# Overlapping the last token pairs with the first expert duos: reordered tail on all engines, PSUM bank assignment of the first duos, and a longer result ring

A Trainium2 kernel in raw Bass, reviewed for correctness before it was run.

## The reference

~~~python
import numpy as np
import jax
import jax.numpy as jnp
def _softmax(x, axis=-1):
    return jax.nn.softmax(x, axis=axis)
def _gelu(x):
    return jax.nn.gelu(x, approximate=True)
def _silu(x):
    return jax.nn.silu(x)
def _sigmoid(x):
    return jax.nn.sigmoid(x)
def _layernorm(x, axis=-1, eps=1e-05):
    m = jnp.mean(x, axis=axis, keepdims=True)
    v = jnp.var(x, axis=axis, keepdims=True)
    return (x - m) / jnp.sqrt(v + eps)
def _scatter_add(tgt, idx, src, axis=0):
    return tgt.at[idx].add(src)
def _segment_sum(src, seg, n):
    return jax.ops.segment_sum(src, seg, n)
kernel_name = 'mk_early_fusion_d1_tok_img1024_r4_94a5b7'
def setup_inputs(seed: int=0):
    np.random.seed(seed)
    _w = jnp.asarray
    def _rec_inputs():
        import jax
        import jax.numpy as jnp
        _rk = jax.random.key(seed)
        x = -0.00016672 + 0.999947 * jax.random.normal(jax.random.fold_in(_rk, 1), (64, 3, 96, 96), jnp.float32)
        txt = 0.00180885 + 1.15405 * jax.random.normal(jax.random.fold_in(_rk, 2), (64, 77, 256), jnp.float32)
        return (x, txt)
    x, txt = _rec_inputs()
    def _L0_tok_setup():
        import jax, jax.numpy as jnp
        import numpy as np
        PATCH = 16
        def _patchify(x, p):
            B, C, H, W = x.shape
            nh, nw = (H // p, W // p)
            x = x.reshape(B, C, nh, p, nw, p)
            x = x.transpose(0, 2, 4, 1, 3, 5)
            return x.reshape(B, nh * nw, C * p * p)
        key = jax.random.key(seed)
        k1, k2, k3, k4, k5 = jax.random.split(key, 5)
        B, C, H = (64, 3, 96)
        d_model = 256
        p = PATCH
        num_patches = (H // p) ** 2
        in_dim = p * p * C
        x = jax.random.normal(k1, (B, C, H, H), dtype=jnp.float32)
        bound = 1.0 / np.sqrt(in_dim)
        W = jax.random.uniform(k2, (d_model, in_dim), dtype=jnp.float32, minval=-bound, maxval=bound)
        b = jax.random.uniform(k3, (d_model,), dtype=jnp.float32, minval=-bound, maxval=bound)
        cls_token = jax.random.normal(k4, (1, 1, d_model), dtype=jnp.float32)
        pos_enc = jax.random.normal(k5, (1, num_patches + 1, d_model), dtype=jnp.float32)
        return {'x': x, 'W': W, 'b': b, 'cls_token': cls_token, 'pos_enc': pos_enc}
    _L0_tok_all = _L0_tok_setup()
    _L0_tok_in = {k: v for k, v in _L0_tok_all.items() if k in ('W', 'b', 'cls_token', 'pos_enc')}
    del _L0_tok_all
    def _L0_attn_setup():
        import jax, jax.numpy as jnp
        import numpy as np
        B, S, E, H = (4, 1024, 256, 16)
        D = E // H
        def _xavier(key, out_f, in_f):
            lim = float(np.sqrt(6.0 / (in_f + out_f)))
            return jax.random.uniform(key, (out_f, in_f), jnp.float32, -lim, lim)
        def _feature_map(t):
            return jax.nn.elu(t) + 1.0
        key = jax.random.key(seed)
        ks = jax.random.split(key, 9)
        x = jax.random.normal(ks[0], (B, S, E), jnp.float32)
        Wq = _xavier(ks[1], E, E)
        Wk = _xavier(ks[2], E, E)
        Wv = _xavier(ks[3], E, E)
        Wo = _xavier(ks[4], E, E)
        bq = jnp.zeros((E,), jnp.float32)
        bk = jnp.zeros((E,), jnp.float32)
        bv = jnp.zeros((E,), jnp.float32)
        bo = jnp.zeros((E,), jnp.float32)
        return {'x': x, 'Wq': Wq, 'bq': bq, 'Wk': Wk, 'bk': bk, 'Wv': Wv, 'bv': bv, 'Wo': Wo, 'bo': bo}
    _L0_attn_all = _L0_attn_setup()
    _L0_attn_in = {k: v for k, v in _L0_attn_all.items() if k in ('Wq', 'bq', 'Wk', 'bk', 'Wv', 'bv', 'Wo', 'bo')}
    del _L0_attn_all
    def _L0_ffn_setup():
        import jax, jax.numpy as jnp
        import numpy as np
        B, S, H, I, E = (2, 1024, 256, 128, 8)
        key = jax.random.key(seed)
        ks = jax.random.split(key, 5)
        scale_h = 1.0 / np.sqrt(H)
        scale_i = 1.0 / np.sqrt(I)
        return {'hidden_states': jax.random.normal(ks[0], (B, S, H), dtype=jnp.float32), 'gate_w': jax.random.normal(ks[1], (E, H), dtype=jnp.float32) * scale_h, 'w_gate': jax.random.normal(ks[2], (E, I, H), dtype=jnp.float32) * scale_h, 'w_up': jax.random.normal(ks[3], (E, I, H), dtype=jnp.float32) * scale_h, 'w_down': jax.random.normal(ks[4], (E, H, I), dtype=jnp.float32) * scale_i}
    _L0_ffn_all = _L0_ffn_setup()
    _L0_ffn_in = {k: v for k, v in _L0_ffn_all.items() if k in ('gate_w', 'w_gate', 'w_up', 'w_down')}
    del _L0_ffn_all
    return {'x': x, 'txt': txt, 'L0_tok_W': _L0_tok_in['W'], 'L0_tok_b': _L0_tok_in['b'], 'L0_tok_cls_token': _L0_tok_in['cls_token'], 'L0_tok_pos_enc': _L0_tok_in['pos_enc'], 'L0_attn_Wq': _L0_attn_in['Wq'], 'L0_attn_bq': _L0_attn_in['bq'], 'L0_attn_Wk': _L0_attn_in['Wk'], 'L0_attn_bk': _L0_attn_in['bk'], 'L0_attn_Wv': _L0_attn_in['Wv'], 'L0_attn_bv': _L0_attn_in['bv'], 'L0_attn_Wo': _L0_attn_in['Wo'], 'L0_attn_bo': _L0_attn_in['bo'], 'L0_ffn_gate_w': _L0_ffn_in['gate_w'], 'L0_ffn_w_gate': _L0_ffn_in['w_gate'], 'L0_ffn_w_up': _L0_ffn_in['w_up'], 'L0_ffn_w_down': _L0_ffn_in['w_down']}
def reference(x, txt, L0_tok_W, L0_tok_b, L0_tok_cls_token, L0_tok_pos_enc, L0_attn_Wq, L0_attn_bq, L0_attn_Wk, L0_attn_bk, L0_attn_Wv, L0_attn_bv, L0_attn_Wo, L0_attn_bo, L0_ffn_gate_w, L0_ffn_w_gate, L0_ffn_w_up, L0_ffn_w_down):
    import jax
    import jax.numpy as jnp
    def _L0_tok_ref(x, W, b, cls_token, pos_enc):
        import jax, jax.numpy as jnp
        import numpy as np
        PATCH = 16
        def _patchify(x, p):
            B, C, H, W = x.shape
            nh, nw = (H // p, W // p)
            x = x.reshape(B, C, nh, p, nw, p)
            x = x.transpose(0, 2, 4, 1, 3, 5)
            return x.reshape(B, nh * nw, C * p * p)
        B = x.shape[0]
        patches = _patchify(x, PATCH)
        proj = jnp.einsum('bnf,df->bnd', patches, W) + b
        cls = jnp.broadcast_to(cls_token, (B, 1, cls_token.shape[-1]))
        out = jnp.concatenate([cls, proj], axis=1) + pos_enc
        return out
    def _L0_attn_ref(x, Wq, bq, Wk, bk, Wv, bv, Wo, bo):
        import jax, jax.numpy as jnp
        import numpy as np
        B, S, E, H = (4, 1024, 256, 16)
        D = E // H
        def _xavier(key, out_f, in_f):
            lim = float(np.sqrt(6.0 / (in_f + out_f)))
            return jax.random.uniform(key, (out_f, in_f), jnp.float32, -lim, lim)
        def _feature_map(t):
            return jax.nn.elu(t) + 1.0
        b, s, _ = x.shape
        Q = (x @ Wq.T + bq).reshape(b, s, H, D)
        K = (x @ Wk.T + bk).reshape(b, s, H, D)
        V = (x @ Wv.T + bv).reshape(b, s, H, D)
        Q = _feature_map(Q)
        K = _feature_map(K)
        KV = jnp.einsum('bshd,bshe->bhde', K, V)
        K_sum = K.sum(axis=1)
        Z = 1.0 / (jnp.einsum('bshd,bhd->bsh', Q, K_sum) + 1e-06)
        out = jnp.einsum('bshd,bhde,bsh->bshe', Q, KV, Z)
        out = out.reshape(b, s, E)
        out = out @ Wo.T + bo
        return out
    def _L0_ffn_ref(hidden_states, gate_w, w_gate, w_up, w_down):
        import jax, jax.numpy as jnp
        import numpy as np
        B, S, H, I, E = (2, 1024, 256, 128, 8)
        b, s, h = hidden_states.shape
        x = hidden_states.reshape(-1, h)
        logits = x @ gate_w.T
        top_v = jnp.max(logits, axis=-1)
        sel = jnp.argmax(logits, axis=-1)
        rw = jax.nn.sigmoid(top_v)
        out = jnp.zeros_like(x)
        n_exp = gate_w.shape[0]
        for e in range(n_exp):
            mask = (sel == e).astype(x.dtype)
            xs = x * (rw * mask)[:, None]
            g = xs @ w_gate[e].T
            u = xs @ w_up[e].T
            out = out + u * jax.nn.silu(g) @ w_down[e].T
        return out.reshape(b, s, h)
    h = _L0_tok_ref(x, L0_tok_W, L0_tok_b, L0_tok_cls_token, L0_tok_pos_enc)
    h = jnp.concatenate([h, txt], axis=1)
    h = h + _L0_attn_ref(_layernorm(h, axis=-1), L0_attn_Wq, L0_attn_bq, L0_attn_Wk, L0_attn_bk, L0_attn_Wv, L0_attn_bv, L0_attn_Wo, L0_attn_bo)
    h = h + _L0_ffn_ref(_layernorm(h, axis=-1), L0_ffn_gate_w, L0_ffn_w_gate, L0_ffn_w_up, L0_ffn_w_down)
    return h
_drawn_inputs = setup_inputs
def setup_inputs(seed=0):
    import zlib
    import numpy as np
    out = dict(_drawn_inputs(seed))
    spreads = {'L0_attn_bq': (0.0, 2.0),
     'L0_attn_bk': (0.0, 2.0),
     'L0_attn_bv': (0.0, 0.1),
     'L0_attn_bo': (0.0, 0.1)}
    factors = {}
    for name, (base, spread) in spreads.items():
        noise = np.random.default_rng([zlib.crc32(name.encode()), seed]).standard_normal(out[name].shape)
        drawn = base * np.exp(spread * noise) if base else spread * noise
        out[name] = jnp.asarray(drawn.astype(out[name].dtype))
    for name, factor in factors.items():
        out[name] = (out[name] * factor).astype(out[name].dtype)
    return out
~~~

## The kernel before

This version passed the check below.

Parts that the change does not touch are left out, as marked.

~~~python
from contextlib import ExitStack
import numpy as np
import concourse.bass as bass
from concourse import mybir
F32 = mybir.dt.float32
F32R = mybir.dt.float32r
BF16 = mybir.dt.bfloat16
I32 = mybir.dt.int32
U32 = mybir.dt.uint32
ALU = mybir.AluOpType
ACT = mybir.ActivationFunctionType
AX_X = mybir.AxisListType.X
P = 128
IMAGES = 64
PAIRS = IMAGES // 2
PATCHES = 36
CLS_AT = PATCHES
TXT = 77
TOK = PATCHES + 1 + TXT
TOKENS = IMAGES * TOK
D = 256
KC = D // P
FEAT = 768
FC = FEAT // P
HEADS = 16
DH = D // HEADS
HPC = P // DH
HALF = P // 2
KVH = HALF + HPC // 2
KVW = 2 * KVH
EXPERTS = 8
INNER = 128
REGION = TOKENS + P
ROW = D + 4
MEAN, GAIN, ID = D, D + 1, D + 2
PT = IMAGES * PATCHES // P
POS_TILES = 9
SEL_W = P + PATCHES + 1
POS_N, POS_LOW = PATCHES + 3, 64
POS_K = POS_LOW + 48
TILES = (TOKENS + EXPERTS * (P - 1)) // P
NO_TOKEN = 1 << 20
EARLY_PAIRS = 23
EARLY_TILES = 32
LATE_TILES = TILES - EARLY_TILES
ENDS_W = 2 * EXPERTS + 1
assert EARLY_TILES <= (EARLY_PAIRS * 2 * TOK - EXPERTS * (P - 1)) // P and EARLY_TILES == LATE_TILES
LN_EPS = 1e-5
Z_EPS = 1e-6
CONSTS = {
    "c_ident": (P, P), "c_earlier": (TOK, TOK), "c_mask": (P, KVW), "c_weight8": (TOK, EXPERTS),
    "c_region": (P, 2 * EXPERTS), "c_regcol": (EXPERTS, 1), "c_tri": (EXPERTS, ENDS_W), "c_gap": (EXPERTS, ENDS_W),
    "c_before": (EXPERTS, EXPERTS),
}
CONST_W = sum(w for _, w in CONSTS.values())
SLOT_W = EARLY_TILES * EXPERTS + EARLY_TILES
ROW_SETS = [range(0, 1), range(1, 2), range(2, 3), range(3, 4), range(4, 6), *(range(n, min(n + 3, 32)) for n in range(6, 32, 3))]
KGW = D + EXPERTS
QW = KGW
RANK_AT, EARLY_AT = KC * KVW, 320
DUO = 2
RESULT_RING = 8
DUOS = TILES // DUO
WARM_FIRST, WARM_THEN = 26, 28
BIAS_ROWS, BIAS_R = (0, 64, 96), 112
DROP_W = KGW + D + D
X_RING = 3
class Turn:
    def __init__(self, m, c, unroll=4):
        self.m, self.c, self.unroll, self.fixed = m, c, unroll, isinstance(m, int)
        self.n = unroll * m + c
    def __add__(self, k):
        return Turn(self.m, self.c + k, self.unroll)
    def __sub__(self, k):
        return Turn(self.m, self.c - k, self.unroll)
    def had(self, back):
        return not self.fixed or self.n - back >= 0
    def within(self, count):
        return not self.fixed or 0 <= self.n < count
    def upto(self, back=0, per=1):
        return per * (self.n - back + 1)
    def slot(self, ring):
        return self.c % ring
    def rounds(self, ring, back=0):
        return self.m * (self.unroll // ring) + (self.c - back) // ring + 1
def build(nc, x, txt, w_tok, pos, wq, bq, wkgv, wo, wo_rows, bias, drop, bias_kv, bo_col, wgu_in, wdown_in, ids, consts, slots, out):
    scratch = nc.dram_tensor("sorted_rows", (EXPERTS * REGION + P, ROW), F32, kind="Internal").ap()
    with ExitStack() as ctx:
        def sb(name, shape, dt=F32, at=ctx):
            return at.enter_context(nc.sbuf_tensor(name, shape, dt))
        def parts(name, shape, at=ctx):
            return sb(name + "_hi", shape, F32R, at), sb(name + "_lo", shape, F32R, at)
        def ps(name, shape):
            return ctx.enter_context(nc.psum_tensor(name, shape, F32))
        def sem(name):
            return ctx.enter_context(nc.semaphore(name))
# ... lines 97 to 196 left out
        X_UNIT = FC * P
        sizes = [4 * X_UNIT, FC * D, KC * (KGW + D), KC * D, KC * KGW, KC * D]
        starts = [sum(sizes[:n]) for n in range(len(sizes) + 1)]
        assert starts[-1] <= staging.shape[1]
        x_in, w_tok_raw, wkgv_raw, wq_raw, wo_raw, wo_rows_s = (staging[:, a:b] for a, b in zip(starts, starts[1:]))
        wkgv_k, wq_k = wkgv_raw.rearrange("p (k w) -> p k w", k=KC), wq_raw.rearrange("p (k w) -> p k w", k=KC)
        wo_gate = wo_raw.rearrange("p (k w) -> p k w", k=KC)[:, :, D:]
        b_kg = ps("b_kg", [P, 2, 512])
        b_v = ps("b_v", [P, 512])
        b_att = ps("b_att", [P, 2, 512])
        b_w = ps("b_w", [P, 2, 512])
        b_t = ps("b_t", [P, 512])
        b_kv = b_att[:, 0, 0:2 * KC * KVH].rearrange("p (a w) -> p a w", w=KVH)
        b_x, b_gu = (b_v[:, :], b_t[:, :]), (b_kg[:, 0, :], b_kg[:, 1, :])
        def turn_a_bank(m):
            return (b_w, b_att)[m.slot(2)][:, 0, 0:DUO * P]
        def down_bank(m):
            return (b_w, b_att)[m.slot(2)][:, 1, 0:DUO * D]
        gate_mean, wo_gates, bo_gate = b_v[:, 0:EXPERTS], b_v[:, EXPERTS:3 * EXPERTS], b_v[0:BIAS_R, 3 * EXPERTS:4 * EXPERTS]
        def turn_attn_bank(p):
            return b_t if p < PAIRS - 1 else b_att[:, 0, :]
        def out_banks(p):
            return b_w if p < PAIRS - 1 else b_att
        def rank_bank(p):
            return b_att[0:TOK, int(p == PAIRS - 3), RANK_AT:RANK_AT + 2 * EXPERTS]
        early_held, early_ends = b_att[0:EXPERTS, 0, EARLY_AT:EARLY_AT + 1], b_att[0:1, 0, EARLY_AT:EARLY_AT + ENDS_W]
        early_before = b_att[0:EXPERTS, 0, EARLY_AT + 32:EARLY_AT + 33]
        region_ends, region_end = b_att[0:1, 1, RANK_AT:RANK_AT + EXPERTS], b_att[0:EXPERTS, 1, EARLY_AT:EARLY_AT + 1]
        tile_ends = b_att[0:1, 1, EARLY_AT + 32:EARLY_AT + 32 + ENDS_W]
        def duo(ring, m, rounds=2):
            first = m.slot(rounds) * DUO
            return ring[:, first:first + DUO]
        def tiles_of(m):
            return [Turn(0, DUO * m.n + k) for k in range(DUO)]
        s_const = sem("s_const")
# ... lines 232 to 317 left out
        act_ready = sem("act_ready")
        turn_a_done = sem("turn_a_done")
        actT_ready = sem("actT_ready")
        down_done = sem("down_done")
        result_ready = sem("result_ready")
        early_pe = sem("early_pe")
        early_chain = sem("early_chain")
        early_ready = sem("early_ready")
        stored = [sem(f"stored{k}") for k in range(RESULT_RING)]
        SMALL_DMAS, WEIGHT_DMAS = 1, 7
        CONST_DMAS = 3
        EXPERT_LOAD = 16
        STEPS_B = range(2, DUOS + 1)
        GU_STEPS, DOWN_STEPS = (8, 9, 11, 12, 14, 15, 17, 18), (22, 24)
        def ahead(eng, value):
            return value if isinstance(value, int) else eng.to_reg(value)
        def straight(steps, step):
            for i in steps:
                step(Turn(0, i))
        def zero_tails(eng, experts):
            eng.wait_ge(table_ready, 1)
            tail = [eng.alloc_register(f"tail{e}") for e in experts]
            eng.reg_load(tail, tail_at[0:1, experts[0]:experts[-1] + 1])
            for register in tail:
                at = eng.snap(register, min_val=0, max_val=EXPERTS * REGION - P)
# ... lines 343 to 367 left out
        def _(sp):
            def load_unit(u):
                k = u.slot(4)
                if u.had(4):
                    sp.wait_ge(x_lo_ready, u.upto(4))
                sp.dma_start(x_in[:, k * X_UNIT:(k + 1) * X_UNIT], x[bass.ds(u.n, 1)]).then_inc(x_loaded[k], 16)
            def load_text(n):
                p = Turn(0, n)
                if p.had(2):
                    sp.wait_ge(mv1_ready, p.upto(2))
                sp.dma_start(rows_all[CLS_AT + 1:TOK, 2 * n:2 * n + 2, 0:D],
                             txt[:, 2 * n:2 * n + 2]).then_inc(s_in[p.slot(2)], 16)
            def patch_rows(k):
                for image, t, first, end in row_pieces(ROW_SETS[k]):
# ... lines 382 to 385 left out
            def load_expert(e):
                sp.dma_start(wgu[:, e], wgu_in[:, e * KC * 2 * INNER:(e + 1) * KC * 2 * INNER]
                             .rearrange("p (k d) -> p k d", k=KC)).then_inc(s_expert_w, 16)
            def load_down(n):
                if n == 0:
                    for k in range(len(ROW_SETS)):
                        sp.wait_ge(patch_in[k], 16 * len(row_pieces(ROW_SETS[k])))
                half = slice(n * EXPERTS // 2, (n + 1) * EXPERTS // 2)
                sp.dma_start(wdown[:, half], wdown_in.rearrange("p (e d) -> p e d", e=EXPERTS)[:, half]).then_inc(s_down_w, 16)
            def cls_rows(n):
                half = slice(n * IMAGES // 2, (n + 1) * IMAGES // 2)
# ... lines 397 to 399 left out
            W_HALF = FC // 2 * D
# ... lines 401 to 409 left out
            sp.dma_start(slots_s[:], slots).then_inc(s_const, 16)
            sp.dma_start(bq_s[:], bq).then_inc(s_small, 16)
            load_unit(Turn(0, 4))
            sp.dma_start(drop_s[:], drop).then_inc(s_weights, 16)
# ... lines 414 to 487 left out
        def _(pool):
            G = nc.gpsimd
# ... lines 490 to 504 left out
            def rstd2_of(p):
# ... lines 506 to 511 left out
                if p >= 4:
                    pool.wait_ge(centred_ready, p - 3)
                G.tensor_scalar(ve2[:], mv2[:, k, :, 1], LN_EPS, None, ALU.add).then_inc(rstd2_step, 1)
                G.tensor_scalar(mean_neg[:, k, :], mv2[:, k, :, 0], -1.0, None, ALU.mult).then_inc(rstd2_step, 1)
                pool.wait_ge(rstd2_step, 5 * p + 1)
                G.tensor_tensor(rstd2[:, k, :], ve2[:], half_neg[0:TOK, :], ALU.pow).then_inc(rstd2_step, 1)
                pool.wait_ge(rstd2_step, 5 * p + 3)
                G.tensor_copy(rows[:, k, :, MEAN], mv2[:, k, :, 0]).then_inc(rstd2_step, 1)
                pool.wait_ge(rstd1_step, 5 * p + 5)
                G.tensor_tensor(ratio[:], spread1[:, p % 8, :], rstd2[:, k, :], ALU.mult).then_inc(rstd2_step, 1)
            def top_value(p):
                pool.wait_ge(top_ready, p + 1)
                pool.wait_ge(rstd2_step, 5 * p + 5)
                if p >= 2:
                    pool.wait_ge(tanh_ready, p - 1)
                G.tensor_tensor(top_n[:, p % 2, :], top[:, p % 2, :], ratio[:], ALU.mult).then_inc(top_n_ready, 1)
            def count_chosen(p):
                pool.wait_ge(chosen_ready, p + 1)
                if p >= 1:
                    pool.wait_ge(rank_done, p)
                    pool.wait_ge(so_far_ready, p)
                G.tensor_tensor(so_far[0:TOK, (p + 1) % 2], so_far[0:TOK, p % 2], chosen[:, p % 2],
                                ALU.add).then_inc(so_far_ready, 1)
            def scatter(p):
                k = p % 4
                pool.wait_ge(tanh_ready, p + 1)
                pool.wait_ge(centred_ready, p + 1)
                G.tensor_scalar(route_w[:], tanh_top[:, p % 2, :], 1.0, 0.5, ALU.add, ALU.mult).then_inc(field_step, 1)
                G.tensor_copy(rows[:, k, :, ID].bitcast(I32), ids_s[:, 2 * p:2 * p + 2]).then_inc(field_step, 1)
                pool.wait_ge(field_step, 4 * p + 1)
                G.tensor_tensor(rows[:, k, :, GAIN], route_w[:], rstd2[:, k, :], ALU.mult).then_inc(field_step, 1)
                pool.wait_ge(place_ready, p + 1)
                G.tensor_copy(place[:, k, :], place_f[:, k, :]).then_inc(field_step, 1)
# ... lines 545 to 578 left out
            bias_link(G.memset(bias_bf[BIAS_ROWS[1]:], 0.0))
            pool.wait_ge(s_bias, 16 * len(BIAS_ROWS))
            bias_parts(slice(0, D))
            pool.wait_ge(s_weights, 16 * WEIGHT_DMAS)
# ... lines 583 to 585 left out
            pool.wait_ge(dropped, 2)
            G.tensor_scalar(wkgv_k[0:1, 0, 0:D], bias_kv_s[:, 0:D], 1.0, None, ALU.add).then_inc(dropped, 1)
            pool.wait_ge(dropped, 4)
            G.tensor_copy(wkgv_k[0:1, 0, KGW:], bias_kv_s[:, D:]).then_inc(dropped, 1)
            drop_first(wq_k, slice(KGW + D, DROP_W)).then_inc(dropped, 1)
            pool.wait_ge(bo_gate_ready, 1)
            bias_parts(slice(D, KGW))
            step(-2)
            step(-1)
            pool.wait_ge(s_const, 16 * CONST_DMAS)
            pool.wait_ge(s_posb, 2)
            pool.wait_ge(patches_ready, PT)
            for i in range(PAIRS + 1):
                step(i)
            count_chosen(PAIRS - 2)
            scatter(PAIRS - 3)
            count_chosen(PAIRS - 1)
            rstd2_of(PAIRS - 2)
            top_value(PAIRS - 2)
            rstd2_of(PAIRS - 1)
            scatter(PAIRS - 2)
            top_value(PAIRS - 1)
            scatter(PAIRS - 1)
            def duo_step(j):
                if (j - 1).within(DUOS):
                    m = j - 1
                    pool.wait_ge(result_ready, m.upto())
                    for t in tiles_of(m):
                        k = t.slot(RESULT_RING)
                        G.indirect_dma_start(
                            out=out, out_offset=bass.IndirectOffsetOnAxis(ap=rows_all[:, t.n, ID:ID + 1].bitcast(I32), axis=0),
                            in_=result[:, k, :], in_offset=None,
                            bounds_check=TOKENS - 1, oob_is_err=False).then_inc(stored[k], 16)
            straight(range(1, DUOS + 1), duo_step)
        @block.scalar
        def _(act):
            S = nc.scalar
            def unit(u):
                k = u.slot(4)
                act.wait_ge(x_loaded[k], 16 * u.rounds(4))
                if u.had(X_RING):
                    act.wait_ge(unit_done, u.upto(X_RING))
                S.copy(xp_hi[:, u.slot(X_RING)].rearrange("p f n -> p (f n)"), x_in[:, k * X_UNIT:(k + 1) * X_UNIT]).then_inc(x_hi_ready, 1)
            def turned(bank=b_t):
                return bank[:, 0:4 * TOK].rearrange("p (k t) -> p k t", k=KC)
            def attention_high(p):
                act.wait_ge(turn_attn_done, p + 1)
                if p >= 1:
                    act.wait_ge(wo_done, p)
                S.copy(attnT_hi[:], turned(turn_attn_bank(p))).then_inc(attnT_hi_ready, 1)
            def bias_row():
                act.wait_ge(bias_row_done, 1)
                S.copy(bias_rows[:], b_w[0:TOK, 0, 0:KGW]).then_inc(bias_row_ready, 1)
            def seed_bias(p):
                act.wait_ge(bias_row_ready, 1)
                act.wait_ge(q_parts, p + 2)
                S.copy(b_w[0:TOK, :, 0:KGW], bias_rows[:].rearrange("p (b w) -> p b w", b=1).to_broadcast([TOK, 2, KGW])).then_inc(bias_seeded, 1)
            def tanh(p):
                act.wait_ge(top_n_ready, p + 1)
# ... lines 645 to 661 left out
            def keys(p):
                act.wait_ge(kg_done, p + 1)
                if p >= 4:
                    act.wait_ge(logits_ready, p - 3)
                S.copy(gate_part[:, p % 4], b_kg[0:TOK, :, D:KGW]).then_inc(gate_part_ready, 1)
                if p >= 1:
                    act.wait_ge(k_ready, p)
                S.activation(k_exp[:], b_kg[0:TOK, :, 0:D], ACT.Exp, bias=one_neg[0:TOK, :]).then_inc(kv_parts, 1)
            def values(p):
# ... lines 671 to 682 left out
            def tokens_high(p):
# ... lines 684 to 686 left out
                S.copy(xnT_hi[:, p % 2, :, 0:2 * TOK], turned()).then_inc(xnT_hi_ready, 1)
            def queries(p):
                act.wait_ge(q_done, p + 1)
                if p >= 1:
# ... lines 691 to 756 left out
            for i in range(PAIRS):
                step(i)
            def duo_step(j):
                if (j - 1).within(DUOS):
                    m = j - 1
                    act.wait_ge(turn_a_done, m.upto())
                    if m.had(3):
                        act.wait_ge(down_done, m.upto(3))
                    S.copy(duo(actT, m, 3), turn_a_bank(m).rearrange("p (t n) -> p t n", t=DUO)).then_inc(actT_ready, 1)
                if j.within(DUOS):
                    m = j
                    act.wait_ge(gu_done, m.upto())
                    for t in tiles_of(m):
                        last = S.activation(silu_g[:, t.slot(4)], b_gu[m.slot(2)][:, t.slot(2) * D:t.slot(2) * D + INNER], ACT.Silu,
                                            scale=rows_all[:, t.n, GAIN:GAIN + 1])
                    last.then_inc(silu_ready, 1)
                if (j + 2).within(DUOS):
                    m = j + 2
                    act.wait_ge(turn_x_done, m.upto())
                    S.copy(duo(xsT, m, 3).rearrange("p t k n -> p (t k n)"), b_x[m.slot(2)]).then_inc(xsT_ready, 1)
            attention_high(PAIRS - 2)
            seed_bias(PAIRS - 2)
            S.activation(silu_ahead[:], bq_s[:, 0:1], ACT.Silu)
            tanh(PAIRS - 4)
            denominators(PAIRS - 1)
            centred(PAIRS - 3)
            tanh(PAIRS - 3)
            attention_high(PAIRS - 1)
            straight(range(-2, 1), duo_step)
            centred(PAIRS - 2)
            tanh(PAIRS - 2)
            duo_step(Turn(0, 1))
            centred(PAIRS - 1)
            tanh(PAIRS - 1)
            straight(STEPS_B, duo_step)
        @block.vector
        def _(dve):
            V = nc.vector
            def low(to, whole, high):
                return V.tensor_tensor(to, whole, high.bitcast(F32), ALU.subtract)
            V.memset(tail_rows[:, 0:ID], 0.0)
            V.memset(tail_rows[:, ID:].bitcast(I32), NO_TOKEN)
            V.memset(half_neg[:], -0.5)
            V.memset(one_neg[:], -1.0)
# ... lines 801 to 824 left out
            def patches_out(t):
                dve.wait_ge(unit_done, t.upto())
                if t.n < POS_TILES:
                    dve.wait_ge(posb_ready, t.n // 2 + 3 if t.n < POS_TILES - 1 else 1)
                V.tensor_tensor(patch_out[:, t.n], patch_bank(t), posb[:, t.n % POS_TILES], ALU.add).then_inc(patches_ready, 1)
            def unit(u):
                k = u.slot(4)
                dve.wait_ge(x_hi_ready, u.upto())
                low(xp_lo[:, u.slot(X_RING)].rearrange("p f n -> p (f n)"), x_in[:, k * X_UNIT:(k + 1) * X_UNIT],
                    xp_hi[:, u.slot(X_RING)].rearrange("p f n -> p (f n)")).then_inc(x_lo_ready, 1)
                if u.had(2):
                    patches_out(u - 2)
# ... lines 837 to 846 left out
            def stats_1(p):
                for k, pairs in enumerate(ROW_SETS):
                    if p == pairs[0]:
                        dve.wait_ge(patch_in[k], 16 * len(row_pieces(pairs)))
                if p == 0:
                    dve.wait_ge(s_cls_rows, 16)
# ... lines 853 to 864 left out
            def masked(p):
# ... lines 866 to 868 left out
                V.tensor_tensor(kv_sb[:], b_kv.rearrange("p a (j w) -> p a j w", j=1).to_broadcast([P, 2 * KC, 2, KVH]),
                                mask.rearrange("p (a j w) -> p a j w", a=1, j=2).to_broadcast([P, 2 * KC, 2, KVH]),
                                ALU.mult).then_inc(kv_ready, 1)
            def queries(p):
                dve.wait_ge(q_parts, p + 1)
                if p >= 1:
                    dve.wait_ge(apply_done, p)
                V.scalar_tensor_tensor(qT[:], q_exp[:], 1.0, q_relu[:], ALU.min, ALU.add).then_inc(q_ready, 1)
            def keys(p):
                dve.wait_ge(kv_parts, p + 1)
# ... lines 879 to 1011 left out
            def gate_columns():
                dve.wait_ge(gate_pe, 2)
                dve.wait_ge(s_bias, 16 * len(BIAS_ROWS))
                V.tensor_copy(wo_gate, wo_gates.rearrange("p (k e) -> p k e", k=KC)).then_inc(gate_step, 1)
                V.tensor_copy(bias_s[:, D:KGW], bo_gate).then_inc(bo_gate_ready, 1)
# ... lines 1017 to 1020 left out
            def room_setup():
                for n in (PT - 2, PT - 1):
                    patches_out(Turn(0, n))
                dve.wait_ge(patches_ready, PT)
                V.memset(v_sb[:, :, :, :, HALF:], 1.0)
                V.memset(rows[:, :, :, ID + 1:], 0.0).then_inc(room_ready, 1)
            units(dve, unit, [
                position, lambda: w_tok_part(0), 0, lambda: w_tok_part(1), 1, 2, 3, 4, 5, tables, *range(6, 10),
                gate_centred, 10, 11, gate_columns, 12, lambda: weight_low(0), 13, lambda: weight_low(1), lambda: step(-2), 14,
                lambda: weight_low(2), 15, 16, 17, lambda: step(-1), room_setup])
            for i in range(PAIRS):
                step(i)
            def duo_step(j):
                if j.within(DUOS):
                    m = j
                    dve.wait_ge(silu_ready, m.upto())
                    if m.had(2):
                        dve.wait_ge(turn_a_done, m.upto(2))
                    for t in tiles_of(m):
                        up = t.slot(2) * D + INNER
                        last = V.scalar_tensor_tensor(act_u[:, t.slot(4)], b_gu[m.slot(2)][:, up:up + INNER], rows_all[:, t.n, GAIN:GAIN + 1],
                                                      silu_g[:, t.slot(4)], ALU.mult, ALU.mult)
                    last.then_inc(act_ready, 1)
                if (j - 1).within(DUOS):
                    m = j - 1
                    dve.wait_ge(down_done, m.upto())
                    if m.had(RESULT_RING // DUO):
                        for t in tiles_of(m):
                            dve.wait_ge(stored[t.slot(RESULT_RING)], 16 * t.rounds(RESULT_RING, RESULT_RING))
                    for t in tiles_of(m):
                        at = t.slot(2) * D
                        last = V.scalar_tensor_tensor(result[:, t.slot(RESULT_RING)], rows_all[:, t.n, 0:D], rows_all[:, t.n, MEAN:MEAN + 1],
                                                      down_bank(m)[:, at:at + D], ALU.add, ALU.add)
                    last.then_inc(result_ready, 1)
            def table_link(ins, count):
                ins.then_inc(table_step, 1)
                dve.wait_ge(table_step, count)
            def late_count():
                dve.wait_ge(table_pe, 1)
                V.tensor_copy(tail_at[:], region_ends).then_inc(table_ready, 1)
                table_link(V.tensor_scalar(held_i[:, 0:1], region_end, con["c_regcol"][:, 0:1], float(P - 1), ALU.subtract, ALU.add), 1)
                table_link(V.tensor_scalar(held_i[:, 1:2], held_i[:, 0:1], P.bit_length() - 1, None, ALU.logical_shift_right), 2)
                table_link(V.tensor_copy(tiles_f[:, 0:1], held_i[:, 1:2]), 3)
                table_link(V.tensor_tensor(tiles_f[:, 1:2], tiles_f[:, 0:1], early_f[:, 2:3], ALU.subtract), 4)
            def late_slots():
                dve.wait_ge(table_pe, 2)
# ... lines 1067 to 1069 left out
                V.tensor_reduce(slot_e[:], past[:], AX_X, ALU.add)
                table_link(V.tensor_tensor(past_n[:], past[:], over_slots(ends[:, 1, EXPERTS:2 * EXPERTS]), ALU.mult), 7)
            def late_rows():
                table_link(V.tensor_reduce(slot_s[:], past_n[:], AX_X, ALU.add), 8)
                table_link(V.scalar_tensor_tensor(slot_r[:], slot_s[:], -float(P), slots_s[:, EARLY_TILES * EXPERTS:],
                                                  ALU.mult, ALU.add), 9)
                table_link(V.scalar_tensor_tensor(slot_r2[:], slot_e[:], float(REGION), slot_r[:], ALU.mult, ALU.add), 10)
                V.tensor_scalar(slot_row[:, EARLY_TILES:], slot_r2[:], ends[:, 1, 2 * EXPERTS:], float(EXPERTS * REGION),
                                ALU.add, ALU.min)
                V.tensor_scalar(slot_expert[:, EARLY_TILES:], slot_e[:], float(EXPERTS - 1), None, ALU.min).then_inc(table_ready, 1)
            masked(PAIRS - 1)
            places(PAIRS - 4)
            attention_low(PAIRS - 2)
            queries(PAIRS - 1)
            route(PAIRS - 3)
            attention(PAIRS - 1)
            residual(PAIRS - 2)
            gate_logits(PAIRS - 2)
            places(PAIRS - 3)
            route(PAIRS - 2)
            attention_low(PAIRS - 1)
            stats_2(PAIRS - 2)
            residual(PAIRS - 1)
            gate_logits(PAIRS - 1)
            places(PAIRS - 2)
            route(PAIRS - 1)
            places(PAIRS - 1)
            late_count()
            stats_2(PAIRS - 1)
            duo_step(Turn(0, 0))
            late_slots()
            duo_step(Turn(0, 1))
            late_rows()
            straight(STEPS_B, duo_step)
        @block.tensor
        def _(pe):
            T = nc.tensor
            def product(to, left, right, start, stop, seeded=False):
                (left_hi, left_lo), (right_hi, right_lo) = left, right
                T.matmul(to, left_hi, right_hi, start=start, stop=False, skip_group_check=seeded)
                T.matmul(to, left_hi, right_lo, start=False, stop=False, skip_group_check=seeded)
                return T.matmul(to, left_lo, right_hi, start=False, stop=stop, skip_group_check=seeded)
            def unit(u):
                xk = u.slot(X_RING)
                if u.had(4):
                    pe.wait_ge(patches_ready, u.upto(4))
                pe.wait_ge(x_lo_ready, u.upto())
                for f in range(FC):
                    if u.fixed and u.n == 0 and f % (FC // 2) == 0:
# ... lines 1119 to 1122 left out
            def rank(p):
# ... lines 1124 to 1134 left out
                if p == PAIRS - 1:
                    pe.wait_ge(logits_ready, PAIRS)
                ranks = rank_bank(p)
                T.matmul(ranks, earlier[:], chosen[:, p % 2].rearrange("p b e -> p (b e)"), start=True, stop=False)
# ... lines 1139 to 1143 left out
            def key_value(p):
                pe.wait_ge(k_ready, p + 1)
                pe.wait_ge(v_ready, p + 1)
                if p == 0:
# ... lines 1148 to 1156 left out
                last.then_inc(kvm_done, 1)
            def turn_attention(p):
                pe.wait_ge(attn_ready, p + 1)
                pe.wait_ge(xnT_lo_ready, min(p + 3, PAIRS))
# ... lines 1161 to 1167 left out
            def project(p):
                k_, tokens = p % 2, [slice(b * TOK, (b + 1) * TOK) for b in range(2)]
                pe.wait_ge(xnT_lo_ready, p + 1)
                if p >= 1:
                    pe.wait_ge(k_ready, p)
                    pe.wait_ge(gate_part_ready, p)
                for b in range(2):
                    to = b_kg[0:TOK, b, 0:KGW]
# ... lines 1176 to 1186 left out
                last.then_inc(kvp_done, 1)
            def project_out(p):
                pe.wait_ge(attnT_lo_ready, p + 1)
                if p < PAIRS - 1:
# ... lines 1191 to 1311 left out
            pe.wait_ge(bias_step, 12)
            T.matmul(b_w[0:TOK, 0, 0:KGW], ones_bf[:], bias_bf[:], start=True, stop=True).then_inc(bias_row_done, 1)
            pe.wait_ge(patches_ready, PT)
            for i in range(PAIRS):
                step(i)
            expert_of = [[pe.alloc_register(f"expert{g}_{k}") for k in range(EXPERT_LOAD)] for g in range(2)]
            def load_experts(g):
                if g * EXPERT_LOAD < EARLY_TILES:
                    pe.wait_ge(early_ready, 1)
# ... lines 1321 to 1323 left out
            def expert(t):
                return pe.snap(expert_of[t.n // EXPERT_LOAD % 2][t.slot(EXPERT_LOAD)], min_val=0, max_val=EXPERTS - 1)
            def gate_up(m, n):
                t = tiles_of(m)[n]
                e, to = expert(t), b_gu[m.slot(2)][:, n * D:n * D + 2 * INNER]
                for k in range(KC):
                    last = T.matmul(to, xsT[:, t.slot(6), k, :], wgu[:, bass.ds(e, 1), k, :], start=(k == 0), stop=(k == KC - 1))
                return last
            def turn_act(m):
                pe.wait_ge(act_ready, m.upto())
                if m.n == 0:
                    pe.wait_ge(logits_ready, PAIRS - 1)
                if m.n == 1:
                    pe.wait_ge(place_ready, PAIRS)
                for t in tiles_of(m):
                    last = T.transpose(turn_a_bank(m)[:, t.slot(2) * P:(t.slot(2) + 1) * P], act_u[:, t.slot(4)], ident)
                last.then_inc(turn_a_done, 1)
            def turn_rows(m):
                if m.n == 0:
                    pe.wait_ge(v_ready, PAIRS)
                if m.n == 1:
                    pe.wait_ge(attnT_lo_ready, PAIRS - 1)
                pe.wait_ge(row_loaded[m.n % 4], 16 * DUO * (m.n // 4 + 1))
                for t in tiles_of(m):
                    for k in range(KC):
                        at = (t.slot(2) * KC + k) * P
                        last = T.transpose(b_x[m.slot(2)][:, at:at + P], rows_all[:, t.n, k * P:(k + 1) * P], ident)
                last.then_inc(turn_x_done, 1)
            def down(m):
                pe.wait_ge(actT_ready, m.upto())
                if m.n == 1:
                    pe.wait_ge(table_step, 5)
                if m.had(2):
                    pe.wait_ge(result_ready, m.upto(2))
                for t in tiles_of(m):
                    e = expert(t)
                    last = T.matmul(down_bank(m)[:, t.slot(2) * D:(t.slot(2) + 1) * D], actT[:, t.slot(6)],
                                    wdown[:, bass.ds(e, 1), :], start=True, stop=True)
                last.then_inc(down_done, 1)
            def duo_step(j):
                g = DUO * j.n // EXPERT_LOAD + 1
                if j.slot(EXPERT_LOAD // DUO) == 4 and 1 < g < TILES // EXPERT_LOAD:
                    load_experts(g)
                m = j
                if m.within(DUOS):
                    if m.n == 0:
                        pe.wait_ge(k_ready, PAIRS)
                        pe.wait_ge(gate_part_ready, PAIRS)
                        pe.wait_ge(s_expert_w, 16 * EXPERTS)
                        pe.wait_ge(s_down_w, 16 * len(DOWN_STEPS))
                    pe.wait_ge(xsT_ready, m.upto())
                    gate_up(m, 0)
                if (j - 1).within(DUOS):
                    turn_act(j - 1)
                if m.within(DUOS):
                    gate_up(m, 1).then_inc(gu_done, 1)
                if (j - 1).within(DUOS):
                    down(j - 1)
                if (j + 2).within(DUOS):
                    turn_rows(j + 2)
            def late_count():
                pe.wait_ge(so_far_ready, PAIRS)
                for b in range(2):
                    T.matmul(region_ends, ones_bf[:, 0:1], so_far[:, PAIRS % 2, b, :], start=(b == 0), stop=(b == 1))
                for b in range(2):
                    last = T.matmul(region_end, so_far[:, PAIRS % 2, b, :], ones_bf[:, 0:1], start=(b == 0), stop=(b == 1))
                last.then_inc(table_pe, 1)
            def late_slots():
                pe.wait_ge(table_step, 4)
                T.matmul(tile_ends, tiles_f[:, 1:2], con["c_tri"], start=True, stop=False)
                T.matmul(tile_ends, early_f[:, 2:3], con["c_gap"], start=False, stop=True).then_inc(table_pe, 1)
            rank(PAIRS - 4)
            key_value(PAIRS - 1)
            load_experts(0)
            turn_attention(PAIRS - 2)
            apply(PAIRS - 1)
            project_out(PAIRS - 2)
            load_experts(1)
            rank(PAIRS - 3)
            turn_attention(PAIRS - 1)
            duo_step(Turn(0, -2))
            rank(PAIRS - 2)
            project_out(PAIRS - 1)
            duo_step(Turn(0, -1))
            rank(PAIRS - 1)
            late_count()
            duo_step(Turn(0, 0))
            late_slots()
            duo_step(Turn(0, 1))
            straight(STEPS_B, duo_step)
def constants():
    f = np.float32
    d, h = np.arange(P), np.arange(HPC)
    own = (d[:, None] // DH == h[None, :]).astype(f)
    e = np.arange(EXPERTS)
    region = np.zeros((P, 2 * EXPERTS), f)
    region[TOK, 0:EXPERTS] = e * REGION
    tables = {
        "c_ident": np.eye(P, dtype=f),
        "c_earlier": np.triu(np.ones((TOK, TOK), f), 1),
        "c_mask": np.concatenate([np.concatenate([np.repeat(part, DH, axis=1), part], axis=1) for part in np.split(own, 2, axis=1)], axis=1),
        "c_weight8": np.tile((EXPERTS - e).astype(f), (TOK, 1)),
# ... lines 1426 to 1465 left out
def kernel(**inputs):
# ... lines 1467 to 1475 left out
    layout = {
# ... lines 1477 to 1487 left out
        "drop": _np.tile(_np.concatenate([v["attn_Wk"][:, 0], v["ffn_gate_w"][:, 0], v["attn_Wv"][:, 0], v["attn_Wq"][:, 0]])[None], (P, 1)),
# ... lines 1489 to 1499 left out
    for name, a in layout.items():
        a = _np.ascontiguousarray(a)
        arrays[f"in_{name}"] = a
        args[name] = nc.dram_tensor(f"in_{name}", a.shape, _mybir.dt.from_np(a.dtype), kind="ExternalInput").ap()
    out = nc.dram_tensor("out_0", (TOKENS, D), _mybir.dt.float32, kind="ExternalOutput").ap()
# ... lines 1505 to 1508 left out
~~~

## The change

The change starts the expert phase before the attention and routing work of the last pairs has finished, so that the tensor engine has work during the drain. The first `DRAIN_DUOS` duos put their transposes and down products in `b_w` only, because `b_att` still serves the last pairs' attention, output projection and ranks. Each engine's tail is interleaved by hand: `act_of` and `result_of` are split out on the vector engine, and `first_products` on the tensor engine. `RESULT_RING` grows to 16 so that early results need not wait for the stores, which Pool issues after its last scatter.

~~~diff
--- before.py
+++ after.py
@@ -58,9 +58,10 @@
 KGW = D + EXPERTS
 QW = KGW
 RANK_AT, EARLY_AT = KC * KVW, 320
 DUO = 2
-RESULT_RING = 8
+RESULT_RING = 16
+DRAIN_DUOS = 3
 DUOS = TILES // DUO
 WARM_FIRST, WARM_THEN = 26, 28
 BIAS_ROWS, BIAS_R = (0, 64, 96), 112
 DROP_W = KGW + D + D
@@ -208,11 +209,11 @@
         b_t = ps("b_t", [P, 512])
         b_kv = b_att[:, 0, 0:2 * KC * KVH].rearrange("p (a w) -> p a w", w=KVH)
         b_x, b_gu = (b_v[:, :], b_t[:, :]), (b_kg[:, 0, :], b_kg[:, 1, :])
         def turn_a_bank(m):
-            return (b_w, b_att)[m.slot(2)][:, 0, 0:DUO * P]
+            return (b_w if m.n < DRAIN_DUOS else (b_w, b_att)[m.slot(2)])[:, 0, 0:DUO * P]
         def down_bank(m):
-            return (b_w, b_att)[m.slot(2)][:, 1, 0:DUO * D]
+            return (b_w if m.n < DRAIN_DUOS else (b_w, b_att)[m.slot(2)])[:, 1, 0:DUO * D]
         gate_mean, wo_gates, bo_gate = b_v[:, 0:EXPERTS], b_v[:, EXPERTS:3 * EXPERTS], b_v[0:BIAS_R, 3 * EXPERTS:4 * EXPERTS]
         def turn_attn_bank(p):
             return b_t if p < PAIRS - 1 else b_att[:, 0, :]
         def out_banks(p):
@@ -326,9 +327,9 @@
         stored = [sem(f"stored{k}") for k in range(RESULT_RING)]
         SMALL_DMAS, WEIGHT_DMAS = 1, 7
         CONST_DMAS = 3
         EXPERT_LOAD = 16
-        STEPS_B = range(2, DUOS + 1)
+        STEPS_B = range(3, DUOS + 1)
         GU_STEPS, DOWN_STEPS = (8, 9, 11, 12, 14, 15, 17, 18), (22, 24)
         def ahead(eng, value):
             return value if isinstance(value, int) else eng.to_reg(value)
         def straight(steps, step):
@@ -598,13 +599,13 @@
             for i in range(PAIRS + 1):
                 step(i)
             count_chosen(PAIRS - 2)
             scatter(PAIRS - 3)
-            count_chosen(PAIRS - 1)
             rstd2_of(PAIRS - 2)
             top_value(PAIRS - 2)
+            scatter(PAIRS - 2)
+            count_chosen(PAIRS - 1)
             rstd2_of(PAIRS - 1)
-            scatter(PAIRS - 2)
             top_value(PAIRS - 1)
             scatter(PAIRS - 1)
             def duo_step(j):
                 if (j - 1).within(DUOS):
@@ -775,18 +776,21 @@
                     act.wait_ge(turn_x_done, m.upto())
                     S.copy(duo(xsT, m, 3).rearrange("p t k n -> p (t k n)"), b_x[m.slot(2)]).then_inc(xsT_ready, 1)
             attention_high(PAIRS - 2)
             seed_bias(PAIRS - 2)
-            S.activation(silu_ahead[:], bq_s[:, 0:1], ACT.Silu)
+            duo_step(Turn(0, -2))
             tanh(PAIRS - 4)
             denominators(PAIRS - 1)
+            S.activation(silu_ahead[:], bq_s[:, 0:1], ACT.Silu)
             centred(PAIRS - 3)
+            duo_step(Turn(0, -1))
+            attention_high(PAIRS - 1)
+            duo_step(Turn(0, 0))
             tanh(PAIRS - 3)
-            attention_high(PAIRS - 1)
-            straight(range(-2, 1), duo_step)
+            duo_step(Turn(0, 1))
             centred(PAIRS - 2)
             tanh(PAIRS - 2)
-            duo_step(Turn(0, 1))
+            duo_step(Turn(0, 2))
             centred(PAIRS - 1)
             tanh(PAIRS - 1)
             straight(STEPS_B, duo_step)
         @block.vector
@@ -1029,30 +1033,32 @@
                 gate_centred, 10, 11, gate_columns, 12, lambda: weight_low(0), 13, lambda: weight_low(1), lambda: step(-2), 14,
                 lambda: weight_low(2), 15, 16, 17, lambda: step(-1), room_setup])
             for i in range(PAIRS):
                 step(i)
+            def act_of(m):
+                dve.wait_ge(silu_ready, m.upto())
+                if m.had(2):
+                    dve.wait_ge(turn_a_done, m.upto(2))
+                for t in tiles_of(m):
+                    up = t.slot(2) * D + INNER
+                    last = V.scalar_tensor_tensor(act_u[:, t.slot(4)], b_gu[m.slot(2)][:, up:up + INNER], rows_all[:, t.n, GAIN:GAIN + 1],
+                                                  silu_g[:, t.slot(4)], ALU.mult, ALU.mult)
+                last.then_inc(act_ready, 1)
+            def result_of(m):
+                dve.wait_ge(down_done, m.upto())
+                if m.had(RESULT_RING // DUO):
+                    for t in tiles_of(m):
+                        dve.wait_ge(stored[t.slot(RESULT_RING)], 16 * t.rounds(RESULT_RING, RESULT_RING))
+                for t in tiles_of(m):
+                    at = t.slot(2) * D
+                    last = V.scalar_tensor_tensor(result[:, t.slot(RESULT_RING)], rows_all[:, t.n, 0:D], rows_all[:, t.n, MEAN:MEAN + 1],
+                                                  down_bank(m)[:, at:at + D], ALU.add, ALU.add)
+                last.then_inc(result_ready, 1)
             def duo_step(j):
                 if j.within(DUOS):
-                    m = j
-                    dve.wait_ge(silu_ready, m.upto())
-                    if m.had(2):
-                        dve.wait_ge(turn_a_done, m.upto(2))
-                    for t in tiles_of(m):
-                        up = t.slot(2) * D + INNER
-                        last = V.scalar_tensor_tensor(act_u[:, t.slot(4)], b_gu[m.slot(2)][:, up:up + INNER], rows_all[:, t.n, GAIN:GAIN + 1],
-                                                      silu_g[:, t.slot(4)], ALU.mult, ALU.mult)
-                    last.then_inc(act_ready, 1)
+                    act_of(j)
                 if (j - 1).within(DUOS):
-                    m = j - 1
-                    dve.wait_ge(down_done, m.upto())
-                    if m.had(RESULT_RING // DUO):
-                        for t in tiles_of(m):
-                            dve.wait_ge(stored[t.slot(RESULT_RING)], 16 * t.rounds(RESULT_RING, RESULT_RING))
-                    for t in tiles_of(m):
-                        at = t.slot(2) * D
-                        last = V.scalar_tensor_tensor(result[:, t.slot(RESULT_RING)], rows_all[:, t.n, 0:D], rows_all[:, t.n, MEAN:MEAN + 1],
-                                                      down_bank(m)[:, at:at + D], ALU.add, ALU.add)
-                    last.then_inc(result_ready, 1)
+                    result_of(j - 1)
             def table_link(ins, count):
                 ins.then_inc(table_step, 1)
                 dve.wait_ge(table_step, count)
             def late_count():
@@ -1078,30 +1084,34 @@
                                 ALU.add, ALU.min)
                 V.tensor_scalar(slot_expert[:, EARLY_TILES:], slot_e[:], float(EXPERTS - 1), None, ALU.min).then_inc(table_ready, 1)
             masked(PAIRS - 1)
             places(PAIRS - 4)
+            queries(PAIRS - 1)
             attention_low(PAIRS - 2)
-            queries(PAIRS - 1)
             route(PAIRS - 3)
             attention(PAIRS - 1)
             residual(PAIRS - 2)
             gate_logits(PAIRS - 2)
-            places(PAIRS - 3)
             route(PAIRS - 2)
             attention_low(PAIRS - 1)
+            act_of(Turn(0, 0))
+            places(PAIRS - 3)
             stats_2(PAIRS - 2)
+            act_of(Turn(0, 1))
             residual(PAIRS - 1)
             gate_logits(PAIRS - 1)
+            result_of(Turn(0, 0))
+            route(PAIRS - 1)
             places(PAIRS - 2)
-            route(PAIRS - 1)
+            stats_2(PAIRS - 1)
+            duo_step(Turn(0, 2))
             places(PAIRS - 1)
             late_count()
-            stats_2(PAIRS - 1)
-            duo_step(Turn(0, 0))
+            duo_step(Turn(0, 3))
             late_slots()
-            duo_step(Turn(0, 1))
+            duo_step(Turn(0, 4))
             late_rows()
-            straight(STEPS_B, duo_step)
+            straight(range(5, DUOS + 1), duo_step)
         @block.tensor
         def _(pe):
             T = nc.tensor
             def product(to, left, right, start, stop, seeded=False):
@@ -1332,9 +1342,10 @@
             def turn_act(m):
                 pe.wait_ge(act_ready, m.upto())
                 if m.n == 0:
                     pe.wait_ge(logits_ready, PAIRS - 1)
-                if m.n == 1:
+                if m.n == DRAIN_DUOS:
+                    pe.wait_ge(logits_ready, PAIRS)
                     pe.wait_ge(place_ready, PAIRS)
                 for t in tiles_of(m):
                     last = T.transpose(turn_a_bank(m)[:, t.slot(2) * P:(t.slot(2) + 1) * P], act_u[:, t.slot(4)], ident)
                 last.then_inc(turn_a_done, 1)
@@ -1350,29 +1361,33 @@
                         last = T.transpose(b_x[m.slot(2)][:, at:at + P], rows_all[:, t.n, k * P:(k + 1) * P], ident)
                 last.then_inc(turn_x_done, 1)
             def down(m):
                 pe.wait_ge(actT_ready, m.upto())
-                if m.n == 1:
+                if m.n == DRAIN_DUOS:
                     pe.wait_ge(table_step, 5)
-                if m.had(2):
+                if 1 <= m.n < DRAIN_DUOS:
+                    pe.wait_ge(result_ready, m.upto(1))
+                elif m.had(2):
                     pe.wait_ge(result_ready, m.upto(2))
                 for t in tiles_of(m):
                     e = expert(t)
                     last = T.matmul(down_bank(m)[:, t.slot(2) * D:(t.slot(2) + 1) * D], actT[:, t.slot(6)],
                                     wdown[:, bass.ds(e, 1), :], start=True, stop=True)
                 last.then_inc(down_done, 1)
+            def first_products(m):
+                if m.n == 0:
+                    pe.wait_ge(k_ready, PAIRS)
+                    pe.wait_ge(gate_part_ready, PAIRS)
+                    pe.wait_ge(s_expert_w, 16 * EXPERTS)
+                    pe.wait_ge(s_down_w, 16 * len(DOWN_STEPS))
+                pe.wait_ge(xsT_ready, m.upto())
             def duo_step(j):
                 g = DUO * j.n // EXPERT_LOAD + 1
-                if j.slot(EXPERT_LOAD // DUO) == 4 and 1 < g < TILES // EXPERT_LOAD:
+                if j.slot(EXPERT_LOAD // DUO) == 4 and g < TILES // EXPERT_LOAD:
                     load_experts(g)
                 m = j
                 if m.within(DUOS):
-                    if m.n == 0:
-                        pe.wait_ge(k_ready, PAIRS)
-                        pe.wait_ge(gate_part_ready, PAIRS)
-                        pe.wait_ge(s_expert_w, 16 * EXPERTS)
-                        pe.wait_ge(s_down_w, 16 * len(DOWN_STEPS))
-                    pe.wait_ge(xsT_ready, m.upto())
+                    first_products(m)
                     gate_up(m, 0)
                 if (j - 1).within(DUOS):
                     turn_act(j - 1)
                 if m.within(DUOS):
@@ -1393,25 +1408,39 @@
                 T.matmul(tile_ends, tiles_f[:, 1:2], con["c_tri"], start=True, stop=False)
                 T.matmul(tile_ends, early_f[:, 2:3], con["c_gap"], start=False, stop=True).then_inc(table_pe, 1)
             rank(PAIRS - 4)
             key_value(PAIRS - 1)
+            turn_attention(PAIRS - 2)
+            turn_rows(Turn(0, 0))
             load_experts(0)
-            turn_attention(PAIRS - 2)
             apply(PAIRS - 1)
             project_out(PAIRS - 2)
-            load_experts(1)
+            turn_rows(Turn(0, 1))
+            first_products(Turn(0, 0))
+            gate_up(Turn(0, 0), 0)
+            turn_attention(PAIRS - 1)
+            gate_up(Turn(0, 0), 1).then_inc(gu_done, 1)
             rank(PAIRS - 3)
-            turn_attention(PAIRS - 1)
-            duo_step(Turn(0, -2))
+            turn_rows(Turn(0, 2))
+            first_products(Turn(0, 1))
+            gate_up(Turn(0, 1), 0)
+            turn_act(Turn(0, 0))
+            gate_up(Turn(0, 1), 1).then_inc(gu_done, 1)
+            project_out(PAIRS - 1)
+            down(Turn(0, 0))
+            turn_rows(Turn(0, 3))
             rank(PAIRS - 2)
-            project_out(PAIRS - 1)
-            duo_step(Turn(0, -1))
+            first_products(Turn(0, 2))
+            gate_up(Turn(0, 2), 0)
+            turn_act(Turn(0, 1))
+            gate_up(Turn(0, 2), 1).then_inc(gu_done, 1)
+            down(Turn(0, 1))
             rank(PAIRS - 1)
             late_count()
-            duo_step(Turn(0, 0))
+            turn_rows(Turn(0, 4))
+            duo_step(Turn(0, 3))
             late_slots()
-            duo_step(Turn(0, 1))
-            straight(STEPS_B, duo_step)
+            straight(range(4, DUOS + 1), duo_step)
 def constants():
     f = np.float32
     d, h = np.arange(P), np.arange(HPC)
     own = (d[:, None] // DH == h[None, :]).astype(f)
~~~

## The check

The check is the build for the chip, then a run in the instruction-level simulator with its race detector on. The run must end, and the outputs must be finite and agree with the reference within bounds. The ways it can end:

A. it passes
B. a data race: two accesses to the same memory (SBUF, PSUM or DRAM) that nothing orders, a PSUM bank conflict among them
C. a semaphore race: a wait that different increments can meet, or an increment or clear that is not ordered with a wait and can change what the wait sees
D. deadlock or hang: instructions wait on each other for ever, whether the build finds the cycle, the simulator stops, or the run times out
E. NaN or inf turns up in an output or on the way
F. wrong values: finite, but they differ from the reference by more than the check allows
G. a read of memory that was never written or still holds another tile's data, or an access out of bounds
H. the build refuses the kernel: no space, an operand or instruction that the hardware rules do not allow, or a check of the builder such as low-precision accumulation
I. the chip stops the program with an error

## The review, before the run

**Rings of the first duos (safe).**
- `b_x`: `turn_rows(2)`, `(3)` and `(4)` follow `first_products(0)`, `(1)` and `(2)`. Those wait `xsT_ready` 1, 2 and 3, so each bank has been copied out before reuse.
- `b_gu`: `gate_up(2, 0)` follows `turn_act(0)`, which waits `act_ready` 1. `gate_up(3, 0)` follows `turn_act(1)`.
- `b_w` bank 0: `turn_act(1)` follows `down(0)`, which waits `actT_ready` 1. `turn_act(2)` follows `down(1)`.
- `b_w` bank 1: `down(1)` and `down(2)` wait `result_ready` 1 and 2 through `m.upto(1)`. `down(4)` waits 3.
- The first write of `b_w` by a duo waits `logits_ready` 31, so `gate_logits(30)` is over.
- `turn_act(3)` waits `logits_ready` 32 and `place_ready` 32. `down(3)` waits `table_step` 5. Both cover `b_att`.

**Expert registers (safe).** `load_experts(1)` now runs at j=4 (g=1), before tile 16 at j=8. Groups 2 and 3 load at j=12 and j=20. Group 2 overwrites group 0's registers after `down(7)`.

**Deadlock (none found in the visible code).**
- `down(0)` needs `actT_ready` 1, which ACT posts at the start of `duo_step(1)`, before it waits `turn_x_done` 4.
- `late_count` needs `so_far_ready` 32, so `count_chosen(31)` after `scatter(30)`. That needs `tanh(30)`, `centred(30)` and `places(30)`, none of which needs `late_count`.
- `result_of(0)` needs `down_done` 1, and PE reaches `down(0)` without it.
- - The hidden SP row loads must not wait on `late_count` for duos 2 and 3.

**Result ring.** `rounds(16, 16)` is right for fixed turns. `result` doubles from 8 to 16 KiB per partition. Its allocation and any aliasing are hidden.

**`b_att` with the moved ranks and places (least trust).** `project_out(31)` writes both banks, 264 columns. `residual(31)` and `gate_logits(31)` read them on the vector engine. `rank_bank(30)` is `b_att[0:TOK, 0, 288:304]`, the same bank 0 and the same partitions.

In the old order `rank(30)` ran before `project_out(31)`. It now runs after it, with only `down(0)` and `turn_rows(3)` between. The visible guard in `rank` is `if p == PAIRS - 1: pe.wait_ge(logits_ready, PAIRS)`, which covers p=31 only. The unchanged `rank` cannot hide that wait for p=30, since the old order would have deadlocked on it.

The other visible waits on the path are `actT_ready` 1 and `row_loaded[3]`; a wait on `chosen_ready` 31 is expected in `rank`. Route(30) precedes `residual(31)` on the vector engine, so none of these implies that the reads are over. Once `project_out(31)` completes, the vector engine can read about 512 columns while PE issues two down matmuls, four transposes and then the rank matmul.

The columns are disjoint, but the Trainium skill's PSUM page says that a TensorE write and a VectorE read on one bank and quadrant collide whatever the columns. The existing p=31 guard only makes sense under that rule.

Two more pairs lost their old order:
- `places(29)` reads bank 1 at column 288. It used to precede `attention_low(31)`, so `attnT_lo_ready` 32 covered it before `project_out(31)` wrote bank 1. It now follows `act_of(0)`, and PE's last vector-engine wait before `project_out(31)` is `act_ready` 1 or `attnT_lo_ready` 32. Only a hidden wait can order them.
- `route(31)` now precedes `places(30)`, so `chosen_ready` 32 no longer shows that `places(30)` has read the columns that `rank(31)` overwrites. A hidden `place_ready` wait in `rank` may cover this.

**chosen buffer (safe).** `route(30)` overwrites slot 0 after `places(28)`. `route(31)` overwrites slot 1 after `places(29)`.

**Numerics.** The arithmetic is unchanged.

Chances: A 25, B 60, C 2, D 5, E 1, F 2, G 2, H 3, I 0.
Forecast: B

## The result

The version failed with a data race.

~~~text
PsumBankConflict: PSUM bank conflict (core 0): DVE READ(b_att) and the earlier PE WRITE(b_att) both use PSUM bank 3, partitions 0-31, and nothing orders them: the earlier instruction is PE instruction #2731 and engine DVE is only synchronized with PE instructions through #2721. Two engines may not access one 2048-byte PSUM bank within the same 32-partition quadrant at the same time, reads included and whether or not their bytes overlap (here partitions 0-113 on PE and 0-113 on DVE): the bank is one single-ported RAM per partition and the hardware does not arbitrate. On trn2 the NEFF runs to completion and NRT reports TRAINIUM_NC_ERROR_TYPE_PSUM_COLLISION (NRT_EXEC_COMPLETED_WITH_ERR, code 1004), a colliding read can return corrupted data and a colliding Activation or DVE write is mostly dropped; measured for every pairing of a PE write, an Activation read or write and a DVE read or write in one block, clean across quadrants and across banks. Order the two with a semaphore wait, or put them on different banks. (neuron-cc's scheduler fences such pairs, in a pass concourse does not run; Tile serializes the accesses to each PSUM bank.)
Prior Instruction I-9892 :  PE Matmult out=[dt.float32@b_att_set+272:[[1024, 114], [1, 16]]] in=[dt.bfloat16@so_far_set+8:[[32, 128], [0, 2], [1, 8]], dt.bfloat16@ones_bf_set:[[114, 128], [1, 114]]] start_tensor_calc=False stop_tensor_calc=True tile_size=(128, 128) tile_position=(0, 0)  update:S[rank_done]++1
Current Instruction I-6066 : DVE TensorTensor wait:S[scattered3]>=224 out=[dt.float32@rows_set+1560:[[2080, 114], [260, 2], [1, 256]]] in=[dt.float32@b_att_set:[[1024, 114], [512, 2], [1, 256]], dt.float32@rows_all_set+16120:[[16640, 114], [260, 2], [1, 256]]] op=AluOpType.add  update:S[h2_ready]++1
~~~

## The repair

A later version passed the same check. Against the failing version:

~~~diff
--- before.py
+++ after.py
@@ -1419,22 +1419,22 @@
             gate_up(Turn(0, 0), 0)
             turn_attention(PAIRS - 1)
             gate_up(Turn(0, 0), 1).then_inc(gu_done, 1)
             rank(PAIRS - 3)
             turn_rows(Turn(0, 2))
             first_products(Turn(0, 1))
             gate_up(Turn(0, 1), 0)
             turn_act(Turn(0, 0))
             gate_up(Turn(0, 1), 1).then_inc(gu_done, 1)
+            rank(PAIRS - 2)
             project_out(PAIRS - 1)
             down(Turn(0, 0))
             turn_rows(Turn(0, 3))
-            rank(PAIRS - 2)
             first_products(Turn(0, 2))
             gate_up(Turn(0, 2), 0)
             turn_act(Turn(0, 1))
             gate_up(Turn(0, 2), 1).then_inc(gu_done, 1)
             down(Turn(0, 1))
             rank(PAIRS - 1)
             late_count()
             turn_rows(Turn(0, 4))
             duo_step(Turn(0, 3))
~~~

## Which parts matter

Each of these was run through the same check:

- only the part of the repair at lines 1428 to 1428 (from `project_out(PAIRS - 1)`) of the failing version: failed with a data race, as before
- only the part of the repair at lines 1431 to 1431 (from `rank(PAIRS - 2)`) of the failing version: deadlocked ("DeadlockException: Deadlock detected! / simulate(): machine quiescent with 9 timeline(s) still parked — deadlock: /   core 0 I-2382: parked on SemWait { wait: SyncWait { sync_type: semaphore, id: 191, ant_name: Some("place_ready"), wait_mode: sem_ge_imm, wait_value: Some(31), wait_reg: None }, receive_overhead_ns: 35 }")

## Why

**The pair.** The reader is `residual(31)`.
- Its second input is `rows_all_set+16120`, and 16120 / 260 = 62 = 2·31.
- Its output starts at `rows_set+1560`, and 1560 / 520 = 3 = 31 % 4.
- It reads columns 0 to 255 of both `b_att` banks.

The writer is a matmul of `rank(30)`.
- Its output is `b_att_set+272` and it increments `rank_done`. `RANK_AT` = KC·KVW = 2·136 = 272, so this is bank 0 of `b_att`, the message's bank 3 (`b_kg` takes 0 and 1, `b_v` takes 2).
- `so_far_set+8` lies in ring slot 0 (a slot holds 16 elements), and `late_count` reading slot `PAIRS % 2` fits slot p % 2 for `rank(p)`. That makes p even.
- `residual(31)` must follow `project_out(31)`. The only even-p rank after that on PE is `rank(30)`.

**The cause.** The old PE tail ran `rank(PAIRS - 2)` and then `project_out(PAIRS - 1)`. The change reversed them: `project_out(31)`, `down(0)`, `turn_rows(3)`, `rank(30)`.

Before, the vector engine's wait for `project_out(31)` also covered `rank(30)`, because PE runs in order. Now that wait stops short of it. The message says the same: DVE is synchronized through PE #2721 and the write is #2731. If #2721 is the last matmul of `project_out(31)`, two down matmuls and four transposes reach #2727, and a four-matmul rank ends at #2731. The full body of `rank` is left out, so the four is inferred, as is that waits and register reads take no number.

Nothing holds `rank(30)` back either. Its visible guard is `if p == PAIRS - 1: pe.wait_ge(logits_ready, PAIRS)`, which applies to p=31 only. The columns are disjoint (0 to 255 against 272 to 287), but the rule is per bank and quadrant.

**The repair.** It is one move: `rank(PAIRS - 2)` goes back in front of `project_out(PAIRS - 1)`. The wait that `residual(31)` already makes for `project_out(31)` then covers it again. The order is real, so this is a cure and not a silenced check.

The new place is also clear of the reads of the transposed attention in that bank, by `attention_high(31)` on ACT and `attention_low(31)` on the vector engine. `turn_act(0)` stands earlier on PE and waits `act_ready` 1. `act_of(0)` follows `attention_low(31)` and waits `silu_ready` 1, which ACT posts after `attention_high(31)`. The rank data survives `project_out(31)`, which as far as shown uses other columns.

**The parts.** Adding the early call alone still raced, most likely because the late `rank(30)` was still there; that report is not printed. Removing the late call alone deadlocked, because then no `rank(30)` exists. In the vector tail `places(30)` comes after `route(31)`. In the Pool tail `scatter(30)` comes before `count_chosen(31)` and waits `place_ready` 31 through `pool.wait_ge(place_ready, p + 1)`. The parked wait has that value, but the message does not name its engine. Both halves are needed.

**No part in it.** `RESULT_RING = 16`, `DRAIN_DUOS`, the `b_w` banks, the expert loads and the ACT, Pool and vector reorderings all stay in the version that passes.

**Not settled.** In the failing version no visible line orders the bank-1 read of `places(29)` before the write of `project_out(31)`. Both come before `residual(31)`, yet the first report names another pair, which suggests a wait in left-out lines. In the repaired order such a wait could also sit in `rank(30)`. A `logits_ready` 32 wait in `rank(30)` at its late place might also have worked; not run.

## On a chip

Yes, if the two accesses overlap in time: the Trainium skill's PSUM page says a TensorE write and a VectorE read in one bank and quadrant raise `PSUM_COLLISION` (status 1004) even on disjoint columns, and that the colliding read mostly returns wrong data. Here that read is the residual sum of the last pair. How often they would overlap on a chip is not shown.

## The review in hindsight

The review was right in letter and in cause. The deciding step was comparing PE's old and new order: "In the old order `rank(30)` ran before `project_out(31)`. It now runs after it". It then found that the `logits_ready` guard covers p=31 only, and argued from the old order that no hidden guard of that kind could exist for p=30. It also asked what else on the path could order the reads of `residual(31)`, and found nothing.

One figure, the start column 288, is wrong both times the review uses it, first in "`b_att[0:TOK, 0, 288:304]`". With `KVH` = 64 + 4 = 68, `KVW` is 136 and `RANK_AT` is 272, as the message shows. The bank is the same, so the verdict does not change.

The two further pairs, `places(29)` against `project_out(31)` and `route(31)` before `places(30)`, were left open for hidden waits. The repaired version keeps those vector-engine orders and passes. The first pair may still owe that to the moved `rank(30)`.

## What to carry to other kernels

When instructions of an in-order engine are reordered, list every wait elsewhere that covered an instruction only because it stood before the one being waited for. A write moved past that point loses the order that this wait gave it, even though no wait was edited. For PSUM, make the list by bank and quadrant and not by column. A guard that names one trip, such as `if p == PAIRS - 1`, is a reason to ask whether the reorder has put another trip in the same position.
